# A change to a kernel

A Trainium2 kernel in raw Bass. Each change is traced through the code before it is run; then its result is given, and at the end why.

## The inputs

From the reference program:

~~~python
kernel_name = 'mk_xattn_ffn_d2_seqx_r8_b9f777'
~~~

The reference program's inputs, by name, type and shape:

~~~text
x: float32 [4, 256, 128]
ctx_1024: float32 [4, 256, 128]
L0_xattn_w_cq: float32 [128]
L0_xattn_b_cq: float32 []
L0_xattn_w_c: float32 [128]
L0_xattn_b_c: float32 []
L0_xattn_w_q: float32 [128]
L0_xattn_b_q: float32 []
L0_xattn_W_l: float32 [128, 512]
L0_xattn_b_l: float32 [128]
L0_ffn_Wg: float32 [128, 8]
L0_ffn_W1: float32 [8, 128, 256]
L0_ffn_W2: float32 [8, 128, 256]
L0_ffn_W3: float32 [8, 256, 128]
L1_xattn_W_q: float32 [128, 128]
L1_xattn_W_k: float32 [128, 128]
L1_xattn_W_v: float32 [128, 128]
L1_xattn_W_o: float32 [128, 128]
L1_xattn_b_o: float32 [128]
L1_ffn_kernel: bfloat16 [128, 128]
L1_ffn_input_scale: float32 [1]
L1_ffn_kernel_scale: float32 [1]
L1_ffn_bias: bfloat16 [128]
~~~

## The kernel

This version passes the check below. Parts that the changes do not touch are left out, as marked.

~~~python
import concourse.bass as bass
from concourse import mybir
from contextlib import ExitStack
P = 128
BATCH, SEQ = 4, 256
TOK = BATCH * SEQ
NT = TOK // P
TPB = SEQ // P
HALF = TOK // 2
TPH = NT // 2
E, HID = 8, 256
HB = HID // P
HALVES = ((0, TPH), (TPH, NT))
CHUNKS = ((0, TPH), (TPH, NT - TPB), (NT - TPB, NT))
UNITS = 2 * E
HEADS, HD = 16, 8
HPG = 4
G = HEADS // HPG
QUAD = 32
SHIFT_ROW = 24
EPS = 1e-5
ATT_SCALE = HD ** -0.5
C_AQ, C_AK, C_ONE, C_IOTA, C_ID = 0, 1, 2, 3, 3 + E
N_CONST = C_ID + P
S_WCQ, S_WQ, S_WC, S_B, S_SIN, S_SK, N_SMALL = 0, 1, 2, 3, 6, 7, 8
def build(nc, x_d, ctx_d, ctxT_d, small_d, const_d, wl_d, bl_d, wg_d, w12_d, w3_d,
          wq_d, wk_d, wv_d, wo_d, bo_d, fk_d, fb_d, rw_d, out_d):
    fp32, r32 = mybir.dt.float32, mybir.dt.float32r
    bf16, fp16 = mybir.dt.bfloat16, mybir.dt.float16
    i32, u32 = mybir.dt.int32, mybir.dt.uint32
    ALU = mybir.AluOpType
    ACT = mybir.ActivationFunctionType
    AX = mybir.AxisListType
    stack = ExitStack()
    with stack:
        def sb(name, shape, dt=fp32):
            return stack.enter_context(nc.sbuf_tensor(name, shape, dt))
        def sem(name):
            return stack.enter_context(nc.semaphore(name))
        def plain(ap):
            return ap.bitcast(fp32)
        const = sb("const", [P, N_CONST])
        small = sb("small", [P, N_SMALL])
        ident = const[:, C_ID:C_ID + P]
        ident16 = sb("ident16", [P, P], bf16)
        expo = sb("expo", [P, NT])
# ... lines 47 to 53 left out
        WX = 2 * HID + HB * P
# ... lines 55 to 106 left out
        hids = sb("hids", [P, 2, 2, HB, HALF], r32)
        vall = sb("vall", [P, NT, P])
        vones = sb("vones", [P, TPB, HEADS, QUAD])
        wx_flat = wx[:, :, :, :].rearrange("p e s c -> p (e s c)")
        km = wx_flat[:, 0:G * HPG * SEQ].rearrange("p (g h k) -> p g h k", g=G, h=HPG)
        qs, qa = (wx_flat[:, (G * HPG + G * n) * SEQ:(G * HPG + G * (n + 1)) * SEQ]
                  .rearrange("p (g q) -> p g q", g=G) for n in range(2))
        N_PROBS = HPG * TPB * SEQ
        probs = raw[:, 0:2 * N_PROBS].rearrange("p (u h k q) -> p u h k q", u=2, h=HPG, k=TPB)
        rest = raw[:, 2 * N_PROBS:]
        ks = rest[:, 0:2 * SEQ].rearrange("p (u k) -> p u k", u=2)
        hiQ = rest[:, 2 * SEQ:3 * SEQ]
        hiK = rest[:, 3 * SEQ:4 * SEQ]
        os_ = rest[:, 4 * SEQ:(4 + G) * SEQ].rearrange("p (g q) -> p g q", g=G)
        negm = sb("negm", [P, 2, TPB, P])
        den = sb("den", [P, TPB, G, HPG])
        ao = sb("ao", [P, TPB, P])
        aoT = sb("aoT", [P, SEQ])
        rs = sb("rs", [P, 3])
        f16, xq = (cpT[:, n * HALF:(n + 1) * HALF].bitcast(bf16) for n in range(2))
        xqT, fovf = ctxT[:, 0:HALF].bitcast(bf16), ctxT[:, HALF:TOK].bitcast(fp16)
        vflat = vall[:, :, :].rearrange("p t d -> p (t d)")
        yb, yz = (vflat[:, n * HALF:(n + 1) * HALF].bitcast(bf16) for n in range(2))
        fv = ccT
        fe = attT[:, 0:2, :, :].rearrange("p a b c -> p (a b c)")
        fq = attT[:, 2:4, :, :].rearrange("p a b c -> p (a b c)")
        kq = sb("kq", [P, P], bf16)
        kovf = sb("kovf", [P, P], fp16)
        kv, ke, kr = (bl[:, :], wv[:, :], wl[:, 0, :])
        res = cT[:, :].rearrange("p (t d) -> p t d", t=NT)
        lone = {i: stack.enter_context(nc.psum_tensor(f"bank{i}", [P, 512], fp32)) for i in (0, 1, 2, 7)}
        pair = [stack.enter_context(nc.psum_tensor(f"banks{i}{i + 1}", [P, 1024], fp32)) for i in (3, 5)]
        bk = [lone[i] if i in lone else pair[(i - 3) // 2][:, 512 * ((i - 3) % 2):512 * ((i - 3) % 2 + 1)]
              for i in range(8)]
        names = """ld_x ld_ctx ld_par ld_w ld_att stored
          setup ident16_s v_zero km_zero w12_hi w12_lo w3_hi w3_lo ctx_hi ctx_lo wqk_hi wqk_lo wg_hi wg_lo v_ps v_ev bl_added bo_added
          st1 ag1 ve1 rs1 ln1 st2 ag2 ve2 rs2 ln2 st3 ag3 ve3 rs3 ln3 st4 ag4 ve4 rs4 ln4
          cT_ps cT_ev cpT_ev cw_ps s_ps s_max s_exp s_rinv s_norm aT_ps aT_ev c2q_ps c2q_ev cc_ev
          bsum_s cv_s row_ps row_max row_exp row_inv bcol_ps bcol_ev q2c_ps q2c_ev w14_s z_ps z_add
          xT_ps xT_hi xT_lo logit_ps logit_ev top_s topi_s gap_s gap_exp route_s
          w12_in0 w12_in1 w3_in0 w3_in1 rwT_ps rwT_ev rw_out rwb0 rwb1 uv_ps tanh_s gate_s hid_s hid_hi hid_lo y_ps y_w y_acc accT_ps moe_s
          x3T_ps x3T_hi x3T_lo proj_ps q_hi k_hi qs_s ks_s km_act km_dve s1_ps s1_max mT_ps qa_s s2_ps p_s
          v_s pv_ps o_ev oT_ps den_s ao_s aoT_ps aoT_ev wo_ps x3_s
          rs_s fv_s q_s ovf_s f_s xq_s fT_ps fT_ev f_ps y_s yz_s out_s""".split()
        S = {n: sem(n) for n in names}
        block = stack.enter_context(nc.Block())
        @block.sync
        def _(sp):
            sp.dma_start(xs[:, :, :], x_d).then_inc(S["ld_x"], 16)
            sp.dma_start(ctxT[:, :], ctxT_d).then_inc(S["ld_ctx"], 16)
            sp.dma_start(ctx[:, :, :], ctx_d).then_inc(S["ld_ctx"], 16)
            sp.dma_start(wl[:, :, :], wl_d).then_inc(S["ld_par"], 16)
            sp.dma_start(w12raw, w12_d).then_inc(S["ld_w"], 16)
            sp.dma_start(w3raw, w3_d).then_inc(S["ld_w"], 16)
            def stage(e, parity, what, used):
                if used:
                    sp.wait_ge(S[used[0]], used[1])
                c0, c1 = (0, 2 * HID) if what == "w12" else (2 * HID, WX)
                src = wx[:, e:e + 1, :, c0:c1] if isinstance(e, int) else wx[:, bass.ds(e, 1), :, c0:c1]
                sp.dma_start(plain(wxs[:, parity:parity + 1, :, c0:c1]), plain(src))\
                    .then_inc(S[f"{what}_in{parity}"], 16)
            def spread(e, parity, reused):
                if reused:
                    sp.wait_ge(S["y_w"], 2 * (e - 1))
                src = rw_d[e:e + 1, :] if isinstance(e, int) else rw_d[bass.ds(e, 1), :]
                sp.dma_start(rwb[:, parity, :], src.broadcast_to([P, TOK])).then_inc(S[f"rwb{parity}"], 16)
            sp.wait_ge(S["w12_lo"], E)
            for parity in range(2):
                stage(parity, parity, "w12", None)
            sp.wait_ge(S["w3_lo"], E // 2)
            for parity in range(2):
                stage(parity, parity, "w3", None)
            sp.wait_ge(S["rwT_ev"], 2)
            sp.dma_start(rw_d, rwT[:, :]).then_inc(S["rw_out"], 16)
            sp.wait_ge(S["rw_out"], 16)
            spread(0, 0, False)
            spread(1, 1, False)
            with sp.Fori(1, E // 2) as i:
                for parity in range(2):
                    e = 2 * i + parity
# ... lines 187 to 189 left out
            for c, span in enumerate(CHUNKS):
                sp.wait_ge(S["out_s"], c + 1)
                sp.dma_start(out_d[:, slice(*span), :], res[:, slice(*span), :]).then_inc(S["stored"], 16)
            sp.wait_ge(S["stored"], 16 * len(CHUNKS))
        @block.gpsimd
        def _(pool):
# ... lines 196 to 200 left out
            def inverse_deviation(n, part, span):
                tiles = slice(*span)
                pool.wait_ge(S[f"ag{n}"], span[1])
                pool.tensor_scalar(vpe[:, tiles], mv[:, tiles, 1], EPS, None, ALU.add).then_inc(S[f"ve{n}"], 1)
                pool.wait_ge(S[f"ve{n}"], part + 1)
                pool.tensor_tensor(rstd[:, tiles], vpe[:, tiles], expo[:, tiles], ALU.pow).then_inc(S[f"rs{n}"], 1)
                pool.wait_ge(S[f"rs{n}"], part + 1)
# ... lines 208 to 226 left out
            def hidden_lo(n, p, first):
                for k in range(HB):
                    pool.wait_ge(S["hid_hi"], HB * n + k + 1)
                    if not first:
                        pool.wait_ge(S["y_ps"], n - 1)
                    pool.tensor_tensor(hids[:, p, 1, k, :], hid[:, k, :], plain(hids[:, p, 0, k, :]),
                                       ALU.subtract).then_inc(S["hid_lo"], 1)
            def accumulate(n, p, first):
                pool.wait_ge(S["y_w"], n + 1)
                cols = slice(p * HALF, (p + 1) * HALF)
                if first:
                    pool.tensor_copy(accT[:, cols], yw[:, p, :]).then_inc(S["y_acc"], 1)
                else:
                    pool.wait_ge(S["y_acc"], n - 1)
                    pool.tensor_tensor(accT[:, cols], accT[:, cols], yw[:, p, :], ALU.add)\
                        .then_inc(S["y_acc"], 1)
            for n in range(4):
                hidden_lo(n, n % 2, n < 2)
                if n >= 2:
                    accumulate(n - 2, n % 2, True)
            with pool.Fori(1, UNITS // 4) as i:
                for j in range(4):
                    hidden_lo(4 * i + j, j % 2, False)
                    accumulate(4 * i + j - 2, j % 2, False)
            for p in range(2):
                accumulate(UNITS - 2 + p, p, False)
            for parity in range(2):
                pool.wait_ge(S[f"w12_in{parity}"], 16 * E // 2)
                pool.wait_ge(S[f"w3_in{parity}"], 16 * E // 2)
            pool.memset(km.bitcast(i32), 0).then_inc(S["km_zero"], 1)
            for h in range(2):
                inverse_deviation(3, h, HALVES[h])
            def values(b, first):
                if not first:
                    pool.wait_ge(S["pv_ps"], G * b)
                pool.wait_ge(S["v_ev"], 2)
                src = vall[:, 0:TPB, :] if first else vall[:, bass.ds(TPB * b, TPB), :]
                pool.tensor_copy(vones[:, :, :, 0:HD], src.rearrange("p t (h d) -> p t h d", h=HEADS))\
                    .then_inc(S["v_s"], 1)
            values(0, True)
            with pool.Fori(1, BATCH) as b:
                values(b, False)
            for c, span in enumerate(CHUNKS):
                inverse_deviation(4, c, span)
        @block.scalar
        def _(act):
            act.dma_start(const[:, :], const_d).then_inc(S["ld_par"], 16)
            act.dma_start(small[:, :], small_d).then_inc(S["ld_par"], 16)
            act.dma_start(bl[:, :], bl_d).then_inc(S["ld_par"], 16)
            act.dma_start(wg[:, :], wg_d).then_inc(S["ld_par"], 16)
            for dst, src in ((wqkraw[:, 0, :], wq_d), (wqkraw[:, 1, :], wk_d), (wv[:, :], wv_d),
                             (wo[:, :], wo_d), (bo[:, :], bo_d), (fk[:, :], fk_d), (fb[:, :], fb_d)):
                act.dma_start(dst, src).then_inc(S["ld_att"], 16)
            act.wait_ge(S["ld_par"], 80)
            act.copy(ident16[:, :], ident).then_inc(S["ident16_s"], 1)
            for h in range(2):
                cols = slice(h * HALF, (h + 1) * HALF)
                act.wait_ge(S["cT_ps"], h + 1)
                act.activation(cpT[:, cols], bk[h][:, :], ACT.Identity, scale=small[:, S_WCQ:S_WCQ + 1],
                               bias=small[:, S_WQ:S_WQ + 1]).then_inc(S["cpT_ev"], 1)
                act.copy(cT[:, cols], bk[h][:, :]).then_inc(S["cT_ev"], 1)
            def w12_hi(*experts):
                act.wait_ge(S["ld_w"], 32)
                for e in experts:
                    act.copy(w12[:, e, 0, :], w12raw[:, e, :]).then_inc(S["w12_hi"], 1)
            def row_exp(b):
                act.wait_ge(S["row_max"], b // 2 + 1)
                c0 = (b % 2) * SEQ
                act.activation(brow[:, b * SEQ:(b + 1) * SEQ], bk[b // 2][0:1, c0:c0 + SEQ], ACT.Exp,
                               bias=bnmax[:, b:b + 1], accum_out=bden[:, b:b + 1]).then_inc(S["row_exp"], 1)
            def turned(b):
                act.wait_ge(S["aT_ps"], b + 1)
                act.copy(attT[:, b, :, :], bk[2 + b][:, :]).then_inc(S["aT_ev"], 1)
# ... lines 300 to 331 left out
            def hidden(n, p, first, second):
                for k in range(HB):
                    act.wait_ge(S["uv_ps"], HB * n + k + 1)
                    if not first:
                        act.wait_ge(S["gate_s"], HB * (n - 1) + k + 1)
                    act.activation(tanhs[:, k, :], bk[2 * k][:, :], ACT.Tanh, scale=0.5).then_inc(S["tanh_s"], 1)
                for k in range(HB):
                    act.wait_ge(S["hid_s"], HB * n + k + 1)
                    if not (first or second):
                        act.wait_ge(S["y_ps"], n - 1)
                    act.copy(hids[:, p, 0, k, :], hid[:, k, :]).then_inc(S["hid_hi"], 1)
# ... lines 343 to 348 left out
            for h in range(2):
                act.wait_ge(S["v_ps"], h + 1)
                act.copy(vall[:, h * TPH:(h + 1) * TPH, :], bk[6 + h][:, :]).then_inc(S["v_ev"], 1)
            hidden(1, 1, False, True)
            for n in range(2, 4):
                hidden(n, n % 2, False, False)
            with act.Fori(1, UNITS // 4) as i:
                for j in range(4):
                    hidden(4 * i + j, j % 2, False, False)
            for h in range(2):
                act.wait_ge(S["x3T_ps"], h + 1)
                act.copy(xT[:, 0, h * HALF:(h + 1) * HALF], bk[h][:, :]).then_inc(S["x3T_hi"], 1)
            def proj_hi(m, first):
                act.wait_ge(S["proj_ps"], m + 1)
                if not first:
                    act.wait_ge(S["ks_s"], m)
                act.copy(hiQ.bitcast(r32), bk[0][:, 0:SEQ]).then_inc(S["q_hi"], 1)
                act.activation(hiK.bitcast(r32), bk[0][:, SEQ:2 * SEQ], ACT.Identity,
                               bias=const[:, C_ONE:C_ONE + 1]).then_inc(S["k_hi"], 1)
            def masked_keys(m, g, first):
                act.wait_ge(S["ks_s"], m + 1)
                if not first:
                    act.wait_ge(S["s2_ps"], 2 * (m - 3))
                for j in range(1, HPG):
                    rows = slice(QUAD * j, QUAD * (j + 1))
                    ins = act.copy(km[rows, g, j, :], ks[rows, g % 2, :])
                ins.then_inc(S["km_act"], 1)
            def exps(m, g, r, first):
                act.wait_ge(S["s2_ps"], 2 * m + r + 1)
                if not first:
                    act.wait_ge(S["pv_ps"], m - 1)
                act.activation(probs[:, g % 2, 2 * r:2 * r + 2, :, :].rearrange("p h k q -> p (h k q)"), pair[r][:, :],
                               ACT.Exp, scale=ATT_SCALE).then_inc(S["p_s"], 1)
            def o_copy(m, g):
                act.wait_ge(S["pv_ps"], m + 1)
                act.copy(os_[:, g, :], bk[7][:, SEQ:2 * SEQ]).then_inc(S["o_ev"], 1)
            def act_batch(b, first, last):
                for g in range(G):
                    m = G * b + g
                    ahead = not (last and g >= 2)
                    if ahead:
                        masked_keys(m + 2, (g + 2) % G, first and g < 2)
                    exps(m, g, 0, first and g < 2)
                    if g == 2 and not first:
                        act.wait_ge(S["aoT_ps"], b)
                        act.copy(aoT[:, :], bk[7][:, 0:SEQ]).then_inc(S["aoT_ev"], 1)
                    if not (first and g == 0):
                        o_copy(m - 1, (g - 1) % G)
                    if not (last and g >= 1):
                        proj_hi(m + 3, False)
                    exps(m, g, 1, first and g < 2)
            act.wait_ge(S["km_zero"], 1)
            proj_hi(0, True)
            masked_keys(0, 0, True)
            proj_hi(1, False)
            masked_keys(1, 1, True)
            proj_hi(2, False)
            act_batch(0, True, False)
            with act.Fori(1, BATCH - 1) as b:
                act_batch(b, False, False)
            act_batch(BATCH - 1, False, True)
            def chunk_v(c):
                cols = slice(CHUNKS[c][0] * P, CHUNKS[c][1] * P)
                act.wait_ge(S["ln4"], CHUNKS[c][1])
                act.activation(fv[:, cols], f16[:, cols], ACT.Copy, scale=rs[:, 0:1]).then_inc(S["fv_s"], 1)
            def chunk_overflow(c):
                cols = slice(CHUNKS[c][0] * P, CHUNKS[c][1] * P)
                act.wait_ge(S["q_s"], c + 2)
                act.activation(fovf[:, cols], fq[:, cols], ACT.Copy, scale=144.0).then_inc(S["ovf_s"], 1)
            def chunk_turned(c):
                cols = slice(CHUNKS[c][0] * P, CHUNKS[c][1] * P)
                n = (CHUNKS[c][1] - CHUNKS[c][0]) * P // 2
                act.wait_ge(S["fT_ps"], c + 1)
                act.copy(xqT[:, cols], bk[1 + c % 2][:, 0:n].bitcast(bf16)).then_inc(S["fT_ev"], 1)
            def chunk_scaled(c):
                cols = slice(CHUNKS[c][0] * P, CHUNKS[c][1] * P)
                act.wait_ge(S["f_ps"], c + 1)
                act.activation(yb[:, cols], bk[3 + c][:, 0:(CHUNKS[c][1] - CHUNKS[c][0]) * P], ACT.Copy,
                               scale=rs[:, 2:3]).then_inc(S["y_s"], 1)
# ... lines 428 to 447 left out
        def _(dve):
            def moments(n, span, ready):
                if n > 1 and span[0] == 0:
                    dve.wait_ge(S[f"ln{n - 1}"], NT)
                for t in range(*span):
                    ready(t)
                    dve.bn_stats(stats[:, t, :], xs[:, t, :]).then_inc(S[f"st{n}"], 1)
                for t in range(*span):
                    dve.wait_ge(S[f"st{n}"], t + 1)
                    dve.bn_aggr(mv[:, t, :], stats[:, t, :]).then_inc(S[f"ag{n}"], 1)
            def scaled(n, part, span, out=xn):
                dve.wait_ge(S[f"ag{n}"], span[1])
                dve.wait_ge(S[f"rs{n}"], part + 1)
                for t in range(*span):
                    dve.tensor_scalar(out[:, t, :], xs[:, t, :], mv[:, t, 0:1], rstd[:, t:t + 1],
                                      ALU.subtract, ALU.mult).then_inc(S[f"ln{n}"], 1)
            def norm(n, ready):
                for h in range(2):
                    moments(n, HALVES[h], ready)
                for h in range(2):
                    scaled(n, h, HALVES[h])
# ... lines 469 to 472 left out
            dve.tensor_tensor(xs[:, :, :], xs[:, :, :], bl[:, :].unsqueeze(1).broadcast_to([P, NT, P]),
                              ALU.add).then_inc(S["bl_added"], 1)
            dve.tensor_tensor(bsum[:, 0:1], small[:, S_B:S_B + 1], small[:, S_B + 1:S_B + 2], ALU.add)\
                .then_inc(S["bsum_s"], 1)
# ... lines 477 to 479 left out
            def normed(b):
                for t in range(TPB * b, TPB * (b + 1)):
                    dve.wait_ge(S["s_exp"], t + 1)
                    dve.reciprocal(rinv[:, t:t + 1], rsum[:, t:t + 1]).then_inc(S["s_rinv"], 1)
                    dve.wait_ge(S["s_rinv"], t + 1)
                    dve.tensor_scalar(att[:, t, :], att[:, t, :], rinv[:, t:t + 1], None, ALU.mult)\
                        .then_inc(S["s_norm"], 1)
# ... lines 487 to 528 left out
            def routing():
# ... lines 530 to 542 left out
                dve.wait_ge(S["gap_exp"], 1)
                dve.tensor_scalar(gap[:, 2, :], gap[:, 1, :], 1.0, 2.0, ALU.add, ALU.mult).then_inc(S["route_s"], 1)
                dve.wait_ge(S["route_s"], 2)
                dve.reciprocal(gap[:, 2, :], gap[:, 2, :]).then_inc(S["route_s"], 1)
                dve.wait_ge(S["route_s"], 3)
                dve.tensor_tensor(gap[:, 3, :], gap[:, 1, :], gap[:, 2, :], ALU.mult).then_inc(S["route_s"], 1)
                iota = const[:, C_IOTA:C_IOTA + E].unsqueeze(1).broadcast_to([P, NT, E])
                for r in range(2):
                    dve.wait_ge(S["route_s"], 4)
                    dve.tensor_tensor(route[:, r, :, :], iota, topf[:, :, r:r + 1].broadcast_to([P, NT, E]),
                                      ALU.is_equal).then_inc(S["route_s"], 1)
                for r in range(2):
                    dve.wait_ge(S["route_s"], 5 + r)
                    dve.tensor_tensor(route[:, r, :, :], route[:, r, :, :],
                                      gap[:, 2 + r, :].unsqueeze(2).broadcast_to([P, NT, E]), ALU.mult)\
                        .then_inc(S["route_s"], 1)
                dve.wait_ge(S["route_s"], 8)
                dve.tensor_tensor(rw[:, :, :], route[:, 0, :, :], route[:, 1, :, :], ALU.add).then_inc(S["route_s"], 1)
            def hidden(n, first):
                for k in range(HB):
                    dve.wait_ge(S["tanh_s"], HB * n + k + 1)
                    if not first:
                        dve.wait_ge(S["hid_s"], HB * (n - 1) + k + 1)
                    dve.scalar_tensor_tensor(gated[:, k, :], tanhs[:, k, :], 1.0, bk[2 * k][:, :],
                                             ALU.add, ALU.mult).then_inc(S["gate_s"], 1)
                    dve.wait_ge(S["gate_s"], HB * n + k + 1)
                    if not first:
                        dve.wait_ge(S["hid_lo"], HB * (n - 1) + k + 1)
                    dve.tensor_tensor(hid[:, k, :], gated[:, k, :], bk[2 * k + 1][:, :], ALU.mult)\
                        .then_inc(S["hid_s"], 1)
            def weigh(n, parity, pair, h, first):
                dve.wait_ge(S["y_ps"], n + 1)
                cols = slice(h * HALF, (h + 1) * HALF)
                dve.wait_ge(S[f"rwb{parity}"], 16 * pair + 16)
                if not first:
                    dve.wait_ge(S["y_acc"], n - 1)
                dve.tensor_tensor(yw[:, h, :], bk[4 + h][:, :], rwb[:, parity, cols], ALU.mult)\
                    .then_inc(S["y_w"], 1)
# ... lines 581 to 583 left out
            for n in range(2, 4):
                hidden(n, False)
                weigh(n - 2, 0, 0, n % 2, True)
            with dve.Fori(1, UNITS // 4) as i:
                for j in range(4):
                    hidden(4 * i + j, False)
# ... lines 590 to 592 left out
            for h in range(2):
                tiles = slice(h * TPH, (h + 1) * TPH)
                dve.wait_ge(S["accT_ps"], h + 1)
                dve.tensor_tensor(xs[:, tiles, :], xs[:, tiles, :],
                                  bk[6 + h][:, :].rearrange("p (t d) -> p t d", t=TPH), ALU.add)\
                    .then_inc(S["moe_s"], 1)
                moments(3, HALVES[h], lambda t: dve.wait_ge(S["moe_s"], h + 1))
            for h in range(2):
                scaled(3, h, HALVES[h])
            for h in range(2):
                cols = slice(h * HALF, (h + 1) * HALF)
                dve.wait_ge(S["x3T_hi"], h + 1)
                dve.tensor_tensor(xT[:, 1, cols], bk[h][:, :], plain(xT[:, 0, cols]), ALU.subtract)\
                    .then_inc(S["x3T_lo"], 1)
            dve.wait_ge(S["ld_att"], 7 * 16)
            dve.tensor_tensor(xs[:, :, :], xs[:, :, :], bo[:, :].unsqueeze(1).broadcast_to([P, NT, P]),
                              ALU.add).then_inc(S["bo_added"], 1)
            def stacks(m, g, first):
                dve.wait_ge(S["q_hi"], m + 1)
                dve.wait_ge(S["k_hi"], m + 1)
                if not first:
                    dve.wait_ge(S["s1_ps"], 4 * (m - 3))
                    dve.wait_ge(S["qa_s"], m - 3)
                dve.scalar_tensor_tensor(qs[:, g, :], hiQ, const[:, C_AQ:C_AQ + 1],
                                         bk[0][:, 0:SEQ], ALU.mult, ALU.add).then_inc(S["qs_s"], 1)
                if not first or g >= 2:
                    dve.wait_ge(S["km_act"], m - 1)
                    dve.wait_ge(S["km_dve"], m - 1)
                dve.scalar_tensor_tensor(ks[:, g % 2, :], hiK, const[:, C_AK:C_AK + 1],
                                         bk[0][:, SEQ:2 * SEQ], ALU.mult, ALU.add).then_inc(S["ks_s"], 1)
            def first_keys(m, g, first):
                dve.wait_ge(S["ks_s"], m + 1)
                if not first:
                    dve.wait_ge(S["s2_ps"], 2 * (m - 3))
                dve.tensor_copy(km[0:QUAD, g, 0, :], ks[0:QUAD, g % 2, :]).then_inc(S["km_dve"], 1)
            def maxima(m, g, pieces, first):
                for r in pieces:
                    dve.wait_ge(S["s1_ps"], 4 * m + r + 1)
                    if not first:
                        dve.wait_ge(S["mT_ps"], m - 1)
                    c0 = SHIFT_ROW + 2 * QUAD * (r % 2)
                    dve.tensor_reduce(negm[:, g % 2, r // 2, c0:c0 + QUAD + 1:QUAD],
                                      bk[1 + r % 2][:, :].rearrange("p (h k) -> p h k", h=2),
                                      AX.X, ALU.max, negate=True).then_inc(S["s1_max"], 1)
            def shifted(m, g, first):
                dve.wait_ge(S["mT_ps"], m + 1)
                dve.wait_ge(S["qs_s"], m + 1)
                if not first:
                    dve.wait_ge(S["s2_ps"], 2 * (m - 3))
                dve.tensor_tensor(qa[:, g, :], bk[2][:, 0:SEQ], plain(qs[:, g, :]), ALU.add).then_inc(S["qa_s"], 1)
            def normalise(b):
                for t in range(TPB):
                    bank = bk[7] if t == 0 else bk[0]
                    heads = bank[:, :].rearrange("p (g h r) -> p g h r", g=G, h=HPG)
                    dve.wait_ge(S["oT_ps"], 2 * b + t + 1)
                    dve.reciprocal(den[:, t, :, :].unsqueeze(3), heads[:, :, :, HD:HD + 1]).then_inc(S["den_s"], 1)
                    dve.wait_ge(S["den_s"], 2 * b + t + 1)
                    dve.tensor_tensor(ao[:, t, :].rearrange("p (g h d) -> p g h d", g=G, h=HPG),
                                      heads[:, :, :, 0:HD], den[:, t, :, :].unsqueeze(3).broadcast_to([P, G, HPG, HD]),
                                      ALU.mult).then_inc(S["ao_s"], 1)
            def add_attention(b, tiles):
                dve.wait_ge(S["wo_ps"], b + 1)
                dve.tensor_tensor(xs[:, tiles, :], xs[:, tiles, :],
                                  bk[7][:, 0:SEQ].rearrange("p (t d) -> p t d", t=TPB), ALU.add)\
                    .then_inc(S["x3_s"], 1)
            def dve_batch(b, first, last):
                for g in range(G):
                    m = G * b + g
                    more = not (last and g == G - 1)
                    ahead = not (last and g >= 2)
                    if more:
                        maxima(m + 1, (g + 1) % G, (0,), first and g == 0)
                    shifted(m, g, first)
                    if ahead:
                        stacks(m + 2, (g + 2) % G, first and g < 2)
                    if more:
                        maxima(m + 1, (g + 1) % G, (1,), first and g == 0)
                    if ahead:
                        first_keys(m + 2, (g + 2) % G, first and g < 2)
                    if g == 1 and not first:
                        normalise(b - 1)
                    if g == 3 and not first:
                        tiles = bass.ds(TPB * (b - 1), TPB) if not last else slice(TPB * (b - 1), TPB * b)
                        add_attention(b - 1, tiles)
                    if more:
                        maxima(m + 1, (g + 1) % G, (2, 3), first and g == 0)
            dve.wait_ge(S["bo_added"], 1)
            dve.wait_ge(S["setup"], 1)
            dve.wait_ge(S["km_zero"], 1)
            for m in range(2):
                stacks(m, m, True)
                first_keys(m, m, True)
            maxima(0, 0, range(4), True)
            dve_batch(0, True, False)
            with dve.Fori(1, BATCH - 1) as b:
                dve_batch(b, False, False)
            dve_batch(BATCH - 1, False, True)
            dve.reciprocal(rs[:, 0:2], small[:, S_SIN:S_SIN + 2]).then_inc(S["rs_s"], 1)
            dve.tensor_tensor(rs[:, 2:3], small[:, S_SIN:S_SIN + 1], small[:, S_SK:S_SK + 1], ALU.mult)\
                .then_inc(S["rs_s"], 1)
            def to_e4m3(dst, v, e, q, ovf, scaled_s, step, base, q_s, ovf_s, h):
                dve.wait_ge(S[scaled_s], h + 1)
                dve.tensor_scalar(e.bitcast(i32), v.bitcast(i32), 0x7F800000, None, ALU.bitwise_and)\
                    .then_inc(S[step], 1)
                dve.wait_ge(S[step], base + 1)
                dve.tensor_scalar(e, e, 2.0 ** -6, 1.5 * 2.0 ** 20, ALU.max, ALU.mult).then_inc(S[step], 1)
                dve.wait_ge(S[step], base + 2)
                dve.tensor_tensor(q, v, e, ALU.add).then_inc(S[step], 1)
                dve.wait_ge(S[step], base + 3)
                dve.tensor_tensor(q, q, e, ALU.subtract).then_inc(S[q_s], 1)
                dve.wait_ge(S[q_s], h + 1)
                dve.wait_ge(S[ovf_s], h + 1)
                dve.scalar_tensor_tensor(dst, ovf, 0.0, q, ALU.mult, ALU.add).then_inc(S["xq_s"], 1)
            def chunk_rounded(c):
                cols = slice(CHUNKS[c][0] * P, CHUNKS[c][1] * P)
                to_e4m3(xq[:, cols], fv[:, cols], fe[:, cols], fq[:, cols], fovf[:, cols],
                        "fv_s", "f_s", 3 * (c + 1), "q_s", "ovf_s", c + 1)
            def chunk_out(c):
                cols = slice(CHUNKS[c][0] * P, CHUNKS[c][1] * P)
                tiles = slice(*CHUNKS[c])
                n = CHUNKS[c][1] - CHUNKS[c][0]
                dve.wait_ge(S["y_s"], c + 1)
                dve.tensor_tensor(yz[:, cols].rearrange("p (t d) -> p t d", t=n),
                                  yb[:, cols].rearrange("p (t d) -> p t d", t=n),
                                  fb[:, :].unsqueeze(1).broadcast_to([P, n, P]), ALU.add).then_inc(S["yz_s"], 1)
                dve.wait_ge(S["yz_s"], c + 1)
                dve.tensor_tensor(res[:, tiles, :], xs[:, tiles, :], yz[:, cols].rearrange("p (t d) -> p t d", t=n),
                                  ALU.add).then_inc(S["out_s"], 1)
            f16_tiles = f16.rearrange("p (t d) -> p t d", t=NT)
            for c in range(2):
# ... lines 723 to 728 left out
            normalise(BATCH - 1)
            add_attention(BATCH - 1, slice(NT - TPB, NT))
            moments(4, CHUNKS[2], lambda t: dve.wait_ge(S["x3_s"], BATCH))
            chunk_out(0)
# ... lines 733 to 737 left out
        def _(pe):
            def three(out, w, x, start, stop):
                pe.matmul(out, w[0], x[0], start=start, stop=False)
                pe.matmul(out, w[0], x[1], start=False, stop=False)
                return pe.matmul(out, w[1], x[0], start=False, stop=stop)
            def turn(ln, out, banks):
                for h in range(2):
                    for t in range(TPH):
                        pe.wait_ge(S[ln], h * TPH + t + 1)
                        ins = pe.transpose(bk[banks[h]][:, t * P:(t + 1) * P], xn[:, h * TPH + t, :], ident)
                    ins.then_inc(S[out], 1)
# ... lines 749 to 751 left out
            def scores_of(b):
                pe.wait_ge(S["cpT_ev"], b // 2 + 1)
                for t in range(TPB):
                    tile = b * TPB + t
                    ins = pe.matmul(bk[2 + b][:, t * SEQ:(t + 1) * SEQ], cpT[:, tile * P:(tile + 1) * P],
                                    ctxT[:, b * SEQ:(b + 1) * SEQ], start=True, stop=True)
                ins.then_inc(S["s_ps"], 1)
            def attention_turned(b):
                pe.wait_ge(S["s_norm"], b * TPB + TPB)
                for t in range(TPB):
                    tile = b * TPB + t
                    for q in range(TPB):
                        ins = pe.transpose(bk[2 + b][:, q * SEQ + t * P:q * SEQ + (t + 1) * P],
                                           att[:, tile, q * P:(q + 1) * P], ident)
                ins.then_inc(S["aT_ps"], 1)
# ... lines 767 to 789 left out
            def context_to_query(b):
                pe.wait_ge(S["aT_ev"], b + 1)
                for q in range(TPB):
                    ins = pe.matmul(bk[b // 2][:, (b % 2) * SEQ:(b % 2 + 1) * SEQ], ctx[:, b * TPB + q, :],
                                    attT[:, b, q, :], start=q == 0, stop=q == TPB - 1)
                if b % 2:
                    ins.then_inc(S["c2q_ps"], 1)
# ... lines 797 to 820 left out
            def logits():
                pe.wait_ge(S["wg_lo"], 1)
                for tile in range(NT):
                    cols = slice(tile * P, (tile + 1) * P)
                    ins = three(bk[7][:, tile * E:(tile + 1) * E], (xT[:, 0, cols], xT[:, 1, cols]),
                                (wgs[:, 0, :], wgs[:, 1, :]), True, True)
                ins.then_inc(S["logit_ps"], 1)
# ... lines 828 to 840 left out
            def down(n, pair, parity, h, first):
                pe.wait_ge(S[f"w3_in{parity}"], 16 * pair + 16)
                pe.wait_ge(S["hid_lo"], HB * (n + 1))
                if not first:
                    pe.wait_ge(S["y_w"], n - 1)
                for k in range(HB):
                    c0 = 2 * HID + k * P
                    ins = three(bk[4 + h][:, :], (wxs[:, parity, 0, c0:c0 + P], wxs[:, parity, 1, c0:c0 + P]),
                                (hids[:, h, 0, k, :], hids[:, h, 1, k, :]), k == 0, k == HB - 1)
                ins.then_inc(S["y_ps"], 1)
# ... lines 851 to 867 left out
            for n in range(2, 4):
                up(n, 0, 1, n % 2, False)
                pe.wait_ge(S["rwT_ev"], 2)
                down(n - 2, 0, 0, n % 2, True)
            with pe.Fori(1, UNITS // 4) as i:
                for j in range(4):
                    up(4 * i + j, i, j // 2, j % 2, False)
# ... lines 875 to 877 left out
            for h in range(2):
# ... lines 879 to 882 left out
                ins.then_inc(S["accT_ps"], 1)
            turn("ln3", "x3T_ps", (0, 1))
            def project(m, g, b, first, late):
                if not first:
                    pe.wait_ge(S["ks_s"], m)
                if late is not None:
                    pe.wait_ge(S["ao_s"], late)
                cols = slice(b * SEQ, (b + 1) * SEQ) if isinstance(b, int) else bass.ds(SEQ * b, SEQ)
                for a, src in enumerate((xT, ctxTs)):
                    ins = three(bk[0][:, a * SEQ:(a + 1) * SEQ],
                                (wqk[:, 0, a, g * P:(g + 1) * P], wqk[:, 1, a, g * P:(g + 1) * P]),
                                (src[:, 0, cols], src[:, 1, cols]), True, True)
                ins.then_inc(S["proj_ps"], 1)
            def scores(m, g, r, first):
                pe.wait_ge(S["qs_s"], m + 1)
                pe.wait_ge(S["km_act"], m + 1)
                pe.wait_ge(S["km_dve"], m + 1)
                if r == 1 and not first:
                    pe.wait_ge(S["qa_s"], m)
                elif r > 1 or not first:
                    pe.wait_ge(S["s1_max"], 4 * m + r - 1)
                t, pair = r // 2, r % 2
                pe.matmul(bk[1 + r % 2][:, :], qs[:, g, t * P:(t + 1) * P],
                          km[:, g, 2 * pair:2 * pair + 2, :].rearrange("p h k -> p (h k)"),
                          start=True, stop=True).then_inc(S["s1_ps"], 1)
            def turn_maxima(m, g):
                pe.wait_ge(S["s1_max"], 4 * (m + 1))
                for t in range(TPB):
                    ins = pe.transpose(bk[2][:, t * P:(t + 1) * P], negm[:, g % 2, t, :], ident)
                ins.then_inc(S["mT_ps"], 1)
            def shifted_scores(m, g, r, first):
                pe.wait_ge(S["qa_s"], m + 1)
                if not first:
                    pe.wait_ge(S["p_s"], 2 * (m - 1) + r + 1)
                for a in range(2):
                    j = 2 * r + a
                    for t in range(TPB):
                        ins = pe.matmul(bk[3 + j][:, t * SEQ:(t + 1) * SEQ], km[:, g, j, t * P:(t + 1) * P],
                                        qa[:, g, :], start=True, stop=True)
                ins.then_inc(S["s2_ps"], 1)
            def outputs(m, g, b, r, first):
                pe.wait_ge(S["p_s"], 2 * m + r + 1)
                pe.wait_ge(S["v_s"], b + 1)
                if not first:
                    pe.wait_ge(S["o_ev"], m)
                for j in range(2 * r, 2 * r + 2):
                    for t in range(TPB):
                        ins = pe.matmul(bk[7][QUAD * j:QUAD * (j + 1), SEQ:2 * SEQ], vones[:, t, g * HPG + j, :],
                                        probs[:, g % 2, j, t, :], start=t == 0, stop=t == TPB - 1,
                                        tile_position=(0, QUAD * j))
                if r == 1:
                    ins.then_inc(S["pv_ps"], 1)
            def turn_outputs(b):
                pe.wait_ge(S["o_ev"], G * (b + 1))
                for t in range(TPB):
                    bank = bk[7] if t == 0 else bk[0]
                    for g in range(G):
                        ins = pe.transpose(bank[:, g * P:(g + 1) * P], os_[:, g, t * P:(t + 1) * P], ident)
                    ins.then_inc(S["oT_ps"], 1)
            def turn_normalised(b):
                pe.wait_ge(S["ao_s"], 2 * (b + 1))
                for t in range(TPB):
                    ins = pe.transpose(bk[7][:, t * P:(t + 1) * P], ao[:, t, :], ident)
                ins.then_inc(S["aoT_ps"], 1)
            def output_layer(b):
                pe.wait_ge(S["aoT_ev"], b + 1)
                for t in range(TPB):
                    ins = pe.matmul(bk[7][:, t * P:(t + 1) * P], aoT[:, t * P:(t + 1) * P], wo[:, :],
                                    start=True, stop=True)
                ins.then_inc(S["wo_ps"], 1)
            def pe_batch(b, first, last):
                for g in range(G):
                    m = G * b + g
                    more = not (last and g == G - 1)
                    late = not first and g > 0
                    turn_maxima(m, g)
                    if not late and not (first and g == 0):
                        outputs(m - 1, (g - 1) % G, b if g else b - 1, 0, first and g == 1)
                    if more:
                        scores(m + 1, (g + 1) % G, 1, False)
                    shifted_scores(m, g, 0, first and g == 0)
                    if late:
                        pe.wait_ge(S["o_ev"], m - 1)
                    if late and g == 1:
                        pe.wait_ge(S["ks_s"], m + 3)
                        turn_outputs(b - 1)
                    if late and g == 2:
                        turn_normalised(b - 1)
                    if late and g == 3:
                        output_layer(b - 1)
                    if more:
                        scores(m + 1, (g + 1) % G, 2, False)
                    shifted_scores(m, g, 1, first and g == 0)
                    if more:
                        scores(m + 1, (g + 1) % G, 3, False)
                    if late and g == 1:
                        pe.wait_ge(S["ao_s"], TPB * b)
                    if late and g == 2:
                        pe.wait_ge(S["aoT_ev"], b)
                    if late and g == 3:
                        pe.wait_ge(S["x3_s"], b)
                    if late:
                        outputs(m - 1, g - 1, b, 0, False)
                    if not (first and g == 0):
                        outputs(m - 1, (g - 1) % G, b if g else b - 1, 1, first and g == 1)
                    if not (last and g >= 2):
                        scores(m + 2, (g + 2) % G, 0, False)
                    if not (last and g >= 1):
                        project(m + 3, (g + 3) % G, b + (g + 3) // G, False, TPB * b if late and g == 1 else None)
            pe.wait_ge(S["x3T_lo"], 2)
            pe.wait_ge(S["ctx_lo"], 1)
            pe.wait_ge(S["wqk_lo"], 1)
            project(0, 0, 0, True, None)
            project(1, 1, 0, False, None)
            for r in range(2):
                scores(0, 0, r, True)
            project(2, 2, 0, False, None)
            for r in range(2, 4):
                scores(0, 0, r, True)
            scores(1, 1, 0, False)
            pe_batch(0, True, False)
            with pe.Fori(1, BATCH - 1) as b:
                pe_batch(b, False, False)
            pe_batch(BATCH - 1, False, True)
# ... lines 1007 to 1012 left out
            def chunk_turn(c):
                pe.wait_ge(S["xq_s"], c + 2)
                if c >= 2:
                    pe.wait_ge(S["fT_ev"], c - 1)
                for t in range(*CHUNKS[c]):
                    c0 = (t - CHUNKS[c][0]) * P // 2
                    ins = pe.transpose(bk[1 + c % 2][:, c0:c0 + P // 2].bitcast(bf16), xq[:, t * P:(t + 1) * P],
                                       ident16[:, :])
                ins.then_inc(S["fT_ps"], 1)
            def chunk_product(c):
                pe.wait_ge(S["fT_ev"], c + 1)
                for t in range(*CHUNKS[c]):
                    c0 = (t - CHUNKS[c][0]) * P
                    ins = pe.matmul(bk[3 + c][:, c0:c0 + P], xqT[:, t * P:(t + 1) * P], kq[:, :],
                                    start=True, stop=True)
                ins.then_inc(S["f_ps"], 1)
# ... lines 1029 to 1034 left out
def kernel(**inputs):
    import numpy as np
    import concourse.bacc as bacc
    from concourse import mybir
    from concourse.bass_utils import run_bass_kernel_spmd as run
    a = {k: np.asarray(v) for k, v in inputs.items()}
    def rows(v):
        return np.ascontiguousarray(np.broadcast_to(v.reshape(1, -1), (P, v.size)))
    def tiles(v):
        return np.ascontiguousarray(v.reshape(NT, P, P).transpose(1, 0, 2))
    def stacked(w):
        out = np.zeros((P, G, HPG, 4, HD), w.dtype)
        out[:, :, :, 0:3, :] = w.reshape(P, G, HPG, 1, HD)
        return out.reshape(P, G * P)
    const = np.zeros((P, N_CONST), np.float32)
    row = np.arange(P) % QUAD
    const[:, C_AQ] = -1.0 * (row // HD == 1)
    const[:, C_AK] = -1.0 * (row // HD == 2) + 1.0 * (row == SHIFT_ROW)
    const[:, C_ONE] = row == SHIFT_ROW
    const[:, C_IOTA:C_IOTA + E] = np.arange(E)
# ... lines 1055 to 1070 left out
    args = [nc.dram_tensor(f"in_{k}", v.shape, mybir.dt.from_np(v.dtype), kind="ExternalInput").ap()
            for k, v in arrays.items()]
    out = nc.dram_tensor("out", (P, NT, P), mybir.dt.float32, kind="ExternalOutput").ap()
    routing = nc.dram_tensor("routing", (E, TOK), mybir.dt.float32, kind="Internal").ap()
# ... lines 1075 to 1078 left out
~~~

## The check

Each version is built for the chip and then run in the instruction-level simulator with its race detector on. The run must end, and the outputs must be finite and agree with the reference within bounds. A version can fail by a data race, a semaphore race, a deadlock, NaN or inf, wrong values, a read of memory that it has not written, or a refusal by the build. The simulator fills memory that was never written with NaN and refuses most reads of bytes that still belong to an earlier tile.

## Change 1, to the kernel above

~~~diff
--- before.py
+++ after.py
@@ -21,6 +21,7 @@
 EPS = 1e-5
 ATT_SCALE = HD ** -0.5
 C_AQ, C_AK, C_ONE, C_IOTA, C_ID = 0, 1, 2, 3, 3 + E
+C_ZERO = C_IOTA
 N_CONST = C_ID + P
 S_WCQ, S_WQ, S_WC, S_B, S_SIN, S_SK, N_SMALL = 0, 1, 2, 3, 6, 7, 8
 def build(nc, x_d, ctx_d, ctxT_d, small_d, const_d, wl_d, bl_d, wg_d, w12_d, w3_d,
@@ -145,7 +146,7 @@
           bsum_s cv_s row_ps row_max row_exp row_inv bcol_ps bcol_ev q2c_ps q2c_ev w14_s z_ps z_add
           xT_ps xT_hi xT_lo logit_ps logit_ev top_s topi_s gap_s gap_exp route_s
           w12_in0 w12_in1 w3_in0 w3_in1 rwT_ps rwT_ev rw_out rwb0 rwb1 uv_ps tanh_s gate_s hid_s hid_hi hid_lo y_ps y_w y_acc accT_ps moe_s
-          x3T_ps x3T_hi x3T_lo proj_ps q_hi k_hi qs_s ks_s km_act km_dve s1_ps s1_max mT_ps qa_s s2_ps p_s
+          x3T_ps x3T_hi x3T_lo proj_ps q_hi k_hi qs_s ks_s km_act km_pool s1_ps s1_max mT_ps qa_s s2_ps p_s
           v_s pv_ps o_ev oT_ps den_s ao_s aoT_ps aoT_ev wo_ps x3_s
           rs_s fv_s q_s ovf_s f_s xq_s fT_ps fT_ev f_ps y_s yz_s out_s""".split()
         S = {n: sem(n) for n in names}
@@ -260,12 +261,32 @@
                 if not first:
                     pool.wait_ge(S["pv_ps"], G * b)
                 pool.wait_ge(S["v_ev"], 2)
-                src = vall[:, 0:TPB, :] if first else vall[:, bass.ds(TPB * b, TPB), :]
+                src = vall[:, TPB * b:TPB * (b + 1), :] if isinstance(b, int) else vall[:, bass.ds(TPB * b, TPB), :]
                 pool.tensor_copy(vones[:, :, :, 0:HD], src.rearrange("p t (h d) -> p t h d", h=HEADS))\
                     .then_inc(S["v_s"], 1)
+                pool.wait_ge(S["v_s"], b + 1)
+            def masked_keys(m, g, first):
+                pool.wait_ge(S["ks_s"], m + 1)
+                if not first:
+                    pool.wait_ge(S["s2_ps"], 2 * (m - 3))
+                for j in range(2, HPG):
+                    rows = slice(QUAD * j, QUAD * (j + 1))
+                    pool.tensor_tensor(km[rows, g, j, :], ks[rows, g % 2, :],
+                                       const[rows, C_ZERO:C_ZERO + 1].broadcast_to([QUAD, SEQ]), ALU.add).then_inc(S["km_pool"], 1)
+                    pool.wait_ge(S["km_pool"], 2 * m + j - 1)
+            def pool_batch(b, first, last):
+                for g in range(G):
+                    if not (last and g >= 2):
+                        masked_keys(G * b + g + 2, (g + 2) % G, first and g < 2)
+                    if g == 0 and not first:
+                        values(b, False)
+            for m in range(2):
+                masked_keys(m, m, True)
             values(0, True)
-            with pool.Fori(1, BATCH) as b:
-                values(b, False)
+            pool_batch(0, True, False)
+            with pool.Fori(1, BATCH - 1) as b:
+                pool_batch(b, False, False)
+            pool_batch(BATCH - 1, False, True)
             for c, span in enumerate(CHUNKS):
                 inverse_deviation(4, c, span)
         @block.scalar
@@ -369,7 +390,7 @@
                 act.wait_ge(S["ks_s"], m + 1)
                 if not first:
                     act.wait_ge(S["s2_ps"], 2 * (m - 3))
-                for j in range(1, HPG):
+                for j in range(2):
                     rows = slice(QUAD * j, QUAD * (j + 1))
                     ins = act.copy(km[rows, g, j, :], ks[rows, g % 2, :])
                 ins.then_inc(S["km_act"], 1)
@@ -392,11 +413,14 @@
                     if g == 2 and not first:
                         act.wait_ge(S["aoT_ps"], b)
                         act.copy(aoT[:, :], bk[7][:, 0:SEQ]).then_inc(S["aoT_ev"], 1)
+                    late = g == 1 and not first
+                    if not (last and g >= 1) and not late:
+                        proj_hi(m + 3, False)
+                    exps(m, g, 1, first and g < 2)
                     if not (first and g == 0):
                         o_copy(m - 1, (g - 1) % G)
-                    if not (last and g >= 1):
+                    if not (last and g >= 1) and late:
                         proj_hi(m + 3, False)
-                    exps(m, g, 1, first and g < 2)
             act.wait_ge(S["km_zero"], 1)
             proj_hi(0, True)
             masked_keys(0, 0, True)
@@ -607,7 +631,7 @@
             dve.wait_ge(S["ld_att"], 7 * 16)
             dve.tensor_tensor(xs[:, :, :], xs[:, :, :], bo[:, :].unsqueeze(1).broadcast_to([P, NT, P]),
                               ALU.add).then_inc(S["bo_added"], 1)
-            def stacks(m, g, first):
+            def stack_queries(m, g, first):
                 dve.wait_ge(S["q_hi"], m + 1)
                 dve.wait_ge(S["k_hi"], m + 1)
                 if not first:
@@ -615,16 +639,13 @@
                     dve.wait_ge(S["qa_s"], m - 3)
                 dve.scalar_tensor_tensor(qs[:, g, :], hiQ, const[:, C_AQ:C_AQ + 1],
                                          bk[0][:, 0:SEQ], ALU.mult, ALU.add).then_inc(S["qs_s"], 1)
+            def stack_keys(m, g, first):
+                dve.wait_ge(S["k_hi"], m + 1)
                 if not first or g >= 2:
                     dve.wait_ge(S["km_act"], m - 1)
-                    dve.wait_ge(S["km_dve"], m - 1)
+                    dve.wait_ge(S["km_pool"], 2 * (m - 1))
                 dve.scalar_tensor_tensor(ks[:, g % 2, :], hiK, const[:, C_AK:C_AK + 1],
                                          bk[0][:, SEQ:2 * SEQ], ALU.mult, ALU.add).then_inc(S["ks_s"], 1)
-            def first_keys(m, g, first):
-                dve.wait_ge(S["ks_s"], m + 1)
-                if not first:
-                    dve.wait_ge(S["s2_ps"], 2 * (m - 3))
-                dve.tensor_copy(km[0:QUAD, g, 0, :], ks[0:QUAD, g % 2, :]).then_inc(S["km_dve"], 1)
             def maxima(m, g, pieces, first):
                 for r in pieces:
                     dve.wait_ge(S["s1_ps"], 4 * m + r + 1)
@@ -662,13 +683,13 @@
                     ahead = not (last and g >= 2)
                     if more:
                         maxima(m + 1, (g + 1) % G, (0,), first and g == 0)
+                    if ahead:
+                        stack_queries(m + 2, (g + 2) % G, first and g < 2)
                     shifted(m, g, first)
                     if ahead:
-                        stacks(m + 2, (g + 2) % G, first and g < 2)
+                        stack_keys(m + 2, (g + 2) % G, first and g < 2)
                     if more:
                         maxima(m + 1, (g + 1) % G, (1,), first and g == 0)
-                    if ahead:
-                        first_keys(m + 2, (g + 2) % G, first and g < 2)
                     if g == 1 and not first:
                         normalise(b - 1)
                     if g == 3 and not first:
@@ -680,8 +701,8 @@
             dve.wait_ge(S["setup"], 1)
             dve.wait_ge(S["km_zero"], 1)
             for m in range(2):
-                stacks(m, m, True)
-                first_keys(m, m, True)
+                stack_queries(m, m, True)
+                stack_keys(m, m, True)
             maxima(0, 0, range(4), True)
             dve_batch(0, True, False)
             with dve.Fori(1, BATCH - 1) as b:
@@ -895,8 +916,10 @@
                 ins.then_inc(S["proj_ps"], 1)
             def scores(m, g, r, first):
                 pe.wait_ge(S["qs_s"], m + 1)
-                pe.wait_ge(S["km_act"], m + 1)
-                pe.wait_ge(S["km_dve"], m + 1)
+                if r % 2 == 0:
+                    pe.wait_ge(S["km_act"], m + 1)
+                else:
+                    pe.wait_ge(S["km_pool"], 2 * (m + 1))
                 if r == 1 and not first:
                     pe.wait_ge(S["qa_s"], m)
                 elif r > 1 or not first:
@@ -975,6 +998,9 @@
                     shifted_scores(m, g, 1, first and g == 0)
                     if more:
                         scores(m + 1, (g + 1) % G, 3, False)
+                    turning = late and g == 1
+                    if not (last and g >= 1) and not turning:
+                        project(m + 3, (g + 3) % G, b + (g + 3) // G, False, None)
                     if late and g == 1:
                         pe.wait_ge(S["ao_s"], TPB * b)
                     if late and g == 2:
@@ -985,10 +1011,10 @@
                         outputs(m - 1, g - 1, b, 0, False)
                     if not (first and g == 0):
                         outputs(m - 1, (g - 1) % G, b if g else b - 1, 1, first and g == 1)
+                    if not (last and g >= 1) and turning:
+                        project(m + 3, (g + 3) % G, b + (g + 3) // G, False, TPB * b)
                     if not (last and g >= 2):
                         scores(m + 2, (g + 2) % G, 0, False)
-                    if not (last and g >= 1):
-                        project(m + 3, (g + 3) % G, b + (g + 3) // G, False, TPB * b if late and g == 1 else None)
             pe.wait_ge(S["x3T_lo"], 2)
             pe.wait_ge(S["ctx_lo"], 1)
             pe.wait_ge(S["wqk_lo"], 1)
~~~

### Trace

1. The diff, in order.
 - `C_ZERO = C_IOTA`: names const column 3.
 - Semaphore `km_dve` replaced by `km_pool`.
 - Pool: `values` gains an int slice and a self-wait on `v_s`. New `masked_keys` writes `km` rows 64-95 (j=2) and 96-127 (j=3). `pool_batch` interleaves the two.
 - Act: `masked_keys` covers j=0,1. `o_copy` moves after `exps(m, g, 1)`; `proj_hi` comes before that exps, or last when `late`.
 - DVE: `stacks` splits into `stack_queries` and `stack_keys`; `first_keys` goes; queries move before `shifted`.
 - PE: `scores` waits on `km_act` or `km_pool` by parity; `project` moves earlier (bank 0).

2. The zero operand. `const[:, C_IOTA:C_IOTA + E] = np.arange(E)` puts 0 in column 3 of every partition, so the add is a copy. The `const` DMA counts in `ld_par`. Does Pool read it ordered? Act waits `ld_par` 80, and Pool earlier waits `hid_hi` from Act; Pool also waits `ks_s`, which follows DVE work. Ordered.

3. Legality of the Pool add. `ks`, `const` and `km` are SBUF; both inputs and the output start at the same partition, 64 or 96, with shape [32, 256]. No PSUM is touched, which the Trainium skill's GPSIMD page forbids. Output is the `km` view of `wx`; `hidden_lo` on Pool already writes an r32 tile from fp32 inputs. Whether Pool rounds r32 exactly as Act does is not printed for `km`; `hids` is the nearest printed Pool use.

4. Memset against the new Pool writes. The skill says consecutive Pool instructions do not order the Q7 cores. `pool.memset(km...)` increments `km_zero`; DVE waits `km_zero` before `stack_keys(0)`, and Pool's `masked_keys(0)` waits `ks_s >= 1`. The memset has therefore completed. PE's zero rows are covered too: `km_act` follows Act's `km_zero` wait.

5. `km_pool` counts. For m=0: j=2 waits 1, j=3 waits 2. For m=15: 31 and 32. Prologue m=0,1, batch 0 m=2..5, loop batches m=6..13, last batch m=14,15. Every m once, in order; Act covers the same set. `scores(m, r odd)` waits `2 * (m + 1)` and reads `km[:, g, 2:4]`, the Pool heads; even r reads heads 0,1 with `km_act`. Correct pairing. `shifted_scores(m)` reads all four heads, but PE has already passed both waits for that m in its scores.

6. Reuse of `ks[:, g % 2]`. `stack_keys(m)` overwrites what m-2 used; it needs `km_act >= m-1` and `km_pool >= 2*(m-1)`, exactly completion of m-2 on both. For m=0,1 no earlier reader exists; m=2,3 have g>=2, so the waits apply. Reuse of `km[g]`: Pool waits `s2_ps >= 2*(m-3)`; for m=4 that is 2, both halves of m=0. MATMULs complete in program order per the Trainium skill, so the m=0 scores are finished too.

7. DVE split. Could `hiQ` be overwritten before `stack_queries(m)` reads it? `proj_hi(m+1)` waits `ks_s >= m+1`, raised by `stack_keys(m)`, which is later on the FIFO DVE queue. Bank 0 is likewise held by `project`'s `ks_s >= m`. `stack_queries` waits both `q_hi` and `k_hi`, so Act has left bank 0 before DVE reads it. The `qs[g]` reuse waits `s1_ps >= 4*(m-3)` and `qa_s >= m-3`, clearing m-4.

8. Deadlock question: `shifted(M)` now stands behind `stack_queries(M+2)`, which needs `proj_hi(M+2)` and `project(M+2)`. PE issues that in group M-1, before `turn_maxima(M)`. Act's `proj_hi(M+2)` is in its group M-1. Prologue: M=0 needs `proj_hi(2)` and `project(2)`, both issued before the batches. No forward dependence for M=0.

9. Middle trip, b=1. Group m=4 (g=0): PE has outputs(3, r=0) needing `o_ev >= 3`, the copy of 2 at the end of Act group 3. Scores(5,1..3) need `km_pool` 12, supplied in Pool batch 0 at g=3. `project(7)` waits `ks_s >= 7`, from `stack_keys(6)` in DVE group 4, which needs masked keys of 4. Act takes `proj_hi(7)`, then `exps(4,1)`, then `o_copy(3)` on `pv_ps >= 4`, from outputs(3, r=1) after that project. No circle.

10. Group m=5, `late` and turning. PE waits `ks_s >= 8` from `stack_keys(7)`, fed by `proj_hi(7)` already taken. It turns outputs into banks 7 and 0; DVE normalises after piece 1 of maxima. PE then waits `ao_s >= 2`, runs outputs(4) both halves, and projects 8 with `ao_s >= 2`. Act: `exps(5,1)`, `o_copy(4)` on `pv_ps >= 5`, `proj_hi(8)`. Producers precede consumers. Placing Act's projection before `o_copy` here is avoided, and PE's order matches.

11. Groups m=6,7: PE's `o_ev >= 5` and `>= 6` come from Act groups 5 and 6. At m=6, Act's copy of `aoT` waits `aoT_ps >= 1`, issued before PE's `aoT_ev` wait. Projects 9 and 10 hit bank 0 after normalisation ended in m=5. Bank 7: outputs still wait `aoT_ev`, then `x3_s`, and the `o_ev` waits keep the delayed `o_copy` from overlapping a PE write there.

12. Pool interleave. In batch b, `values(b)` follows masked_keys(4b+2) and waits `pv_ps >= 4b`. For b=1 that is outputs(3, r=1) in PE group 4. Nothing before it in group 4 needs masked_keys(7). Keys 7 are first needed by scores(7,1) in PE group 6. The value copy is needed by outputs(4) in group 5, `v_s >= 2`. No cycle; `vones` reuse is protected by the same wait.

13. Last batch, b=3. `values(3, False)` takes slice 6:8, `pv_ps >= 12`. Act and PE project only at g=0 (m=15). At g=1, `ks_s >= 16` is met by `stack_keys(15)` in DVE group 13. Pool then reaches the final deviations. Middle lines of the tail are left out, but the printed chunk work is behind the last batch's semaphores on PE.

14. Weighing. No certain fault appeared. The riskiest new access is Pool's write of `km` heads 2,3 read by PE; `pe.wait_ge(S["km_pool"], 2 * (m + 1))` closes it, and `2 * (m - 1)` closes the `ks` reuse. The reordered queries and projections form no cycle in the groups run. Forecast: it passes, with a small residue for an operand check on Pool or a queue cycle missed.

Verdict before the run: it passes the check (chance of passing: 88 in 100).

### Result

The version passed the check.

## Why change 1 passed

A near version failed with a data race:

~~~text
PsumBankConflict: PSUM bank conflict (core 0): DVE READ(bank0) and the earlier Activation READ(bank0) both use PSUM bank 0, partitions 0-31, and nothing orders them: the earlier instruction is Activation instruction #126 and engine DVE is only synchronized with Activation instructions through #125.
Prior Instruction I-711 : ACT Activation out=[dt.float32r@raw_set+4864:[[6144, 128], [1, 256]]] in=[dt.float32@bank0_set+256:[[512, 128], [1, 256]], dt.float32@const_set+2:[[139, 128], [1, 1]], 1, 0] func=ActivationFunctionType.Identity  update:S[k_hi]++1
[cut]
~~~

From that version to this one:

~~~diff
--- before.py
+++ after.py
@@ -265,4 +265,5 @@
                 pool.tensor_copy(vones[:, :, :, 0:HD], src.rearrange("p t (h d) -> p t h d", h=HEADS))\
                     .then_inc(S["v_s"], 1)
+                pool.wait_ge(S["v_s"], b + 1)
             def masked_keys(m, g, first):
                 pool.wait_ge(S["ks_s"], m + 1)
@@ -633,4 +634,5 @@
             def stack_queries(m, g, first):
                 dve.wait_ge(S["q_hi"], m + 1)
+                dve.wait_ge(S["k_hi"], m + 1)
                 if not first:
                     dve.wait_ge(S["s1_ps"], 4 * (m - 3))
~~~

The change splits `stacks` and moves the query half earlier on DVE. The easiest break was bank 0, which that half reads as `bk[0][:, 0:SEQ]` while Act's `proj_hi` may still be reading `bk[0][:, SEQ:2 * SEQ]` to make `hiK`. `dve.wait_ge(S["k_hi"], m + 1)` in `stack_queries` keeps it right: DVE starts only after Act's second read of the bank.

The near version lacked that line and waited for `q_hi` alone. Its message matches: a DVE read of bank 0 against Activation #126, I-711, an Identity over `bank0_set+256` that carries the `k_hi` update. DVE was synchronized only through #125, likely the `q_hi` copy.

The columns are disjoint, but bank and partitions are shared. The rule stands in the message and in the Trainium skill's PSUM page: two engines may not use one bank and quadrant together, read against read included. The wait that `stack_keys` keeps comes too late for the query read.

The near version also lacked `pool.wait_ge(S["v_s"], b + 1)`. The message does not concern it, and its removal alone is not run.

The trace in hindsight. The forecast was right. Step 7 decided it: "`stack_queries` waits both `q_hi` and `k_hi`, so Act has left bank 0 before DVE reads it" is exactly what the near version lacked. Step 14 nevertheless named the Pool writes of `km` as the riskiest access.

Step 9 is false in "Scores(5,1..3) need `km_pool` 12": only r=1 and r=3 wait for 12, while r=2 waits for `km_act` 6, as step 5's pairing implies. The order found there survives.

Step 3's rounding doubt rested on behaviour that is not printed, and step 13's tail on left-out lines. The pass settles the tail for the simulator, along with the cycle and operand doubts of step 14, and shows that the rounding there stays within the check's bounds; it does not settle whether Pool rounds exactly as Act does, nor rounding on the chip.

To carry over. When a routine that waits for two reads of one PSUM bank is split, check that each half reading the bank still waits for the other engine's last read of it, even where the columns differ.
